# A change to a kernel

A Trainium2 kernel in raw Bass. Each change is traced through the code before it is run; then its result is given, and at the end why.

## The inputs

From the reference program:

~~~python
kernel_name = 'mk_cond_resid_d2_seqx_r4_0dcb30'
~~~

The reference program's inputs, by name, type and shape:

~~~text
x: float32 [2, 1024, 256]
cond_1024: float32 [2, 256]
L0_cond_Wx: float32 [256, 1024]
L0_cond_Wh: float32 [256, 1024]
L0_cond_b: float32 [1024]
L1_cond_weight: float32 [256, 256]
~~~

## The kernel

This version passes the check below.

~~~python
import concourse.bass as bass
from concourse import mybir
from contextlib import ExitStack
P = 128
F32 = mybir.dt.float32
ACT = mybir.ActivationFunctionType
ALU = mybir.AluOpType
def build(nc, x, cond, Wx, Wh, b, w, out):
    B, SEQ, D = x.shape
    K = D // P
    G = 4
    Q = P // G
    T = Q // B
    SETS = 2
    BODY = SETS * T
    NBLK = SEQ // T
    XL = 2
    TT = SEQ // P
    NX = B * TT
    NXT = NX * K
    I_, F_, O_, G_ = range(G)
    NU, NF = 3 * B, 2 * B
    NT = NU + NF + B
    SEL = ([(3 * bb + 1, G_, bb) for bb in range(B)] + [(3 * bb + 2, I_, bb) for bb in range(B)]
           + [(NU + 2 * bb + 1, F_, bb) for bb in range(B)] + [(NU + NF + bb, O_, bb) for bb in range(B)])
    CW, C0 = 16, 3
    WARM = 2
    XS = 64
    TM = 64
    HC = 2 * K
    ctx = ExitStack()
    with ctx:
        def sb(name, shape):
            return ctx.enter_context(nc.sbuf_tensor(name, shape, F32))
        def sem(name):
            return ctx.enter_context(nc.semaphore(name))
        wx_sb = sb("wx_sb", [P, K, G * D])
        wh_sb = sb("wh_sb", [P, K, G * D])
        bias_sb = sb("bias_sb", [P, G * D])
        ready = sb("ready", [P, HC])
        ones = sb("ones", [P, Q])
        ident = sb("ident", [P, P])
        sel = sb("sel", [P, T, NT])
        xrow = sb("xrow", [P, B, TT, D])
        xT = sb("xT", [P, K, SEQ + T, B])
        xblk = sb("xblk", [P, SETS, K, T, B])
        hst = sb("hst", [P, SETS, K, T * (Q + B)])
        hist = sb("hist", [P, SEQ, K, B])
        gates = sb("gates", [P, K, P])
        ucst = sb("ucst", [P, NU])
        cell = sb("cell", [P, K, CW])
        tanhc = sb("tanhc", [P, K, B])
        condT = sb("condT", [P, K, B])
        ysq = sb("ysq", [P, K, B])
        yscale = sb("yscale", [P, K, B])
        w_sb = sb("w_sb", [P, K, D])
        wsq = sb("wsq", [P, K, D])
        dm = sb("dm", [P, B, D])
        wmod = sb("wmod", [P, B, K, D])
        ores = sb("ores", [P, B, TT, D])
        pA = [[ctx.enter_context(nc.psum_tensor(f"pA{s}{j}", [P, 512], F32)) for j in range(K)] for s in range(SETS)]
        pT = [ctx.enter_context(nc.psum_tensor(f"pT{j}", [P, 512], F32)) for j in range(K)]
        pX = [ctx.enter_context(nc.psum_tensor(f"pX{s}", [P, 512], F32)) for s in range(2)]
        s_wx, s_wh, s_b, s_c, s_w, s_out = (sem(n) for n in ("s_wx", "s_wh", "s_b", "s_c", "s_w", "s_out"))
        s_x = [sem(f"s_x{n}") for n in range(B * XL)]
        s_ms, s_id, s_xT, s_xTc, s_scale, s_setup = (sem(n) for n in ("s_ms", "s_id", "s_xT", "s_xTc", "s_scale", "s_setup"))
        s_xb, s_fill, s_hcopied = (sem(n) for n in ("s_xb", "s_fill", "s_hcopied"))
        s_a = [sem(f"s_a{j}") for j in range(K)]
        s_sa = [sem(f"s_sa{j}") for j in range(K)]
        s_t = [sem(f"s_t{j}") for j in range(K)]
        s_u = [sem(f"s_u{j}") for j in range(K)]
        s_cell = [sem(f"s_cell{j}") for j in range(K)]
        s_kept = [sem(f"s_kept{j}") for j in range(K)]
        s_th = [sem(f"s_th{j}") for j in range(K)]
        s_h = [sem(f"s_h{j}") for j in range(K)]
        s_ysq, s_dmp, s_sqrt, s_dm, s_wm, s_xn, s_y, s_yc, s_yd = (
            sem(n) for n in ("s_ysq", "s_dmp", "s_sqrt", "s_dm", "s_wm", "s_xn", "s_y", "s_yc", "s_yd"))
        block = ctx.enter_context(nc.Block())
        def chunk(q, j):
            return slice(q * D + j * P, q * D + (j + 1) * P)
        def hcols(ls, j):
            st, t = divmod(ls % BODY, T)
            return hst[:, st, j, (Q + B) * t:(Q + B) * t + B]
        @block.sync
        def _(sp):
            for n in range(B * XL):
                bb, lo = n // XL, n % XL * (TT // XL)
                sp.dma_start(xrow[:, bb, lo:lo + TT // XL, :],
                             x[bb, lo * P:(lo + TT // XL) * P, :].rearrange("(n p) d -> p n d", p=P)).then_inc(s_x[n], 16)
                if n == 0:
                    sp.dma_start(wx_sb[:, :, :], Wx.rearrange("(k p) g -> p k g", p=P)).then_inc(s_wx, 16)
                    sp.dma_start(wh_sb[:, :, :], Wh.rearrange("(k p) g -> p k g", p=P)).then_inc(s_wh, 16)
            for n in range(NX):
                bb, tt = n // TT, n % TT
                sp.wait_ge(s_yc, n + 1)
                sp.dma_start(out[bb, tt * P:(tt + 1) * P, :], ores[:, bb, tt, :]).then_inc(s_out, 16)
            sp.wait_ge(s_out, 16 * NX)
        @block.gpsimd
        def _(pool):
            pool.memset(ident[:, :], 0.0).then_inc(s_ms, 1)
            pool.wait_ge(s_ms, 1)
            pool.affine_select(out=ident[:, :], in_=ident[:, :], compare_op=ALU.not_equal, fill=1.0,
                               base=0, pattern=[[-1, P]], channel_multiplier=1).then_inc(s_id, 1)
            pool.memset(xT[:, :, SEQ:SEQ + T, :], 0.0).then_inc(s_xb, 1)
            for n in range(HC):
                pool.memset(ready[:, n:n + 1], 0.0).then_inc(s_hcopied, 1)
            pool.wait_ge(s_xTc, NXT)
            pool.tensor_copy(xblk[:, 0, :, :, :], xT[:, :, 0:T, :]).then_inc(s_xb, 1)
            with pool.Fori(0, NBLK // SETS) as it:
                i = it * SETS
                for st in range(SETS):
                    pool.wait_ge(s_fill, i + (st + 1))
                    pool.tensor_copy(xblk[:, 1 - st, :, :, :], xT[:, :, bass.ds((i + (st + 1)) * T, T), :]).then_inc(s_xb, 1)
                    for j in range(K):
                        pool.wait_ge(s_h[j], (i + (st + 1)) * T + 1)
                    for j in range(K):
                        diag = [hst[:, n, j, :].rearrange("p (t c) -> p t c", c=Q + B)[:, :, 0:B] for n in range(SETS)]
                        pool.tensor_copy(hist[:, bass.ds((i + st) * T, T - 1), j, :], diag[st][:, 1:T, :]).then_inc(s_hcopied, 1)
                        pool.tensor_copy(hist[:, bass.ds((i + st) * T + (T - 1), 1), j, :], diag[1 - st][:, 0:1, :]).then_inc(s_hcopied, 1)
        @block.scalar
        def _(act):
            for bb in range(B):
                act.dma_start(condT[:, :, bb], cond[bb, :].rearrange("(k p) -> p k", p=P),
                              allow_slow_non_contiguous=True).then_inc(s_c, 16)
            act.wait_ge(s_setup, 1)
            act.dma_start(bias_sb[0:1, :], b.rearrange("(a n) -> a n", a=1)).then_inc(s_b, 16)
            act.dma_start(w_sb[:, :, :], w.rearrange("(k p) o -> p k o", p=P)).then_inc(s_w, 16)
            act.wait_ge(s_dmp, 1)
            act.activation(dm[:, :, :], pX[0][:, :].rearrange("p (b d) -> p b d", b=B), ACT.Sqrt).then_inc(s_sqrt, 1)
            with act.Fori(0, SEQ, BODY) as i:
                for ls in range(BODY):
                    st, t = divmod(ls, T)
                    for j in range(K):
                        act.wait_ge(s_a[j], i + (ls + 1))
                        for lo in range(0, P, TM):
                            act.activation(gates[:, j, lo:lo + TM], pA[st][j][:, lo:lo + TM], ACT.Sigmoid).then_inc(s_sa[j], 1)
                    for j in range(K):
                        act.wait_ge(s_cell[j], i + (ls + 1))
                        act.activation(tanhc[:, j, :], pT[j][:, NT + 1:NT + NF:2], ACT.Tanh, scale=2.0).then_inc(s_th[j], 1)
            for n in range(NX):
                act.wait_ge(s_y, n + 1)
                act.activation(ores[:, n // TT, n % TT, :], pX[n % 2][:, 0:D], ACT.Copy).then_inc(s_yc, 1)
        @block.tensor
        def _(pe):
            pe.wait_ge(s_id, 1)
            for n in range(NX):
                if n % (TT // XL) == 0:
                    pe.wait_ge(s_x[n // (TT // XL)], 16)
                bb, tt = n // TT, n % TT
                for k in range(K):
                    m = n * K + k
                    if m >= 2:
                        pe.wait_ge(s_xTc, m - 1)
                    pe.transpose(pX[m % 2][:, 0:P], xrow[:, bb, tt, k * P:(k + 1) * P], ident[:, :]).then_inc(s_xT, 1)
            pe.wait_ge(s_ysq, 1)
            pe.wait_ge(s_xTc, NXT)
            for bb in range(B):
                for k in range(K):
                    last = pe.matmul(pX[0][:, bb * D:(bb + 1) * D], ysq[:, k, bb:bb + 1].broadcast_to([P, P]), wsq[:, k, :],
                                     start=(k == 0), stop=(k == K - 1))
            last.then_inc(s_dmp, 1)
            def fill(st, j, part):
                for q in range(G):
                    d = pA[st][j][q * Q:(q + 1) * Q, 0:P]
                    if part == 0:
                        last = pe.matmul(d, ones[:, :], bias_sb[:, chunk(q, j)], start=True, stop=False, skip_group_check=True)
                    else:
                        last = pe.matmul(d, xblk[:, st, part - 1, :, :], wx_sb[:, part - 1, chunk(q, j)], start=False,
                                         stop=False, skip_group_check=True)
                return last
            FILLS = [(j, part) for j in range(K) for part in range(1 + K)]
            def rec(st, t, j, k, lo=0, hi=P):
                M = B * (t + 1)
                for q in range(G):
                    last = pe.matmul(pA[st][j][q * Q:q * Q + M, lo:hi], hst[:, st, k, Q * t:Q * t + M],
                                     wh_sb[:, k, q * D + j * P + lo:q * D + j * P + hi],
                                     start=False, stop=True, skip_group_check=True)
                return last
            pe.wait_ge(s_scale, 3)
            pe.wait_ge(s_xb, 2)
            for j, part in FILLS:
                last = fill(0, j, part)
            last.then_inc(s_fill, 1)
            with pe.Fori(0, SEQ, BODY) as i:
                for ls in range(BODY):
                    st, t = divmod(ls, T)
                    pe.wait_ge(s_h[0], i + (ls + 1))
                    rec(st, t, 0, 0)
                    rec(st, t, 1, 0, 0, XS)
                    pe.wait_ge(s_h[1], i + (ls + 1))
                    rec(st, t, 0, 1).then_inc(s_a[0], 1)
                    rec(st, t, 1, 0, XS, P)
                    rec(st, t, 1, 1).then_inc(s_a[1], 1)
                    for j in range(K):
                        pe.wait_ge(s_kept[j], i + (ls + 1))
                        for n in range(P // TM):
                            lo = n * TM
                            pe.wait_ge(s_sa[j], (i + ls) * (P // TM) + (n + 1))
                            last = pe.matmul(pT[j][lo:lo + TM, 0:NT], gates[:, j, lo:lo + TM], sel[:, t, :], start=True, stop=True)
                        last.then_inc(s_t[j], 1)
                    n = t - (T - len(FILLS))
                    if n >= 0:
                        if n == 0:
                            pe.wait_ge(s_xb, i // T + (st + 3))
                        last = fill(1 - st, *FILLS[n])
                        if n == len(FILLS) - 1:
                            last.then_inc(s_fill, 1)
                    for _ in range(WARM - (n >= 0)):
                        pe.matmul(pX[0][0:Q, 0:P], ones[:, :], wh_sb[:, 0, 0:P], start=True, stop=True)
            pe.wait_ge(s_wm, B * K)
            for n in range(NX):
                bb, tt = n // TT, n % TT
                pe.wait_ge(s_xn, 1)
                if n >= 2:
                    pe.wait_ge(s_yc, n - 1)
                for k in range(K):
                    xs = xT[:, k, tt * P:(tt + 1) * P, bb]
                    pe.matmul(pX[n % 2][:, 0:D], xs, wmod[:, bb, k, :], start=(k == 0), stop=False, skip_group_check=True)
                for k in range(K):
                    xs = xT[:, k, tt * P:(tt + 1) * P, bb]
                    last = pe.matmul(pX[n % 2][:, k * P:(k + 1) * P], xs, ident[:, :], start=False, stop=(k == K - 1), skip_group_check=True)
                last.then_inc(s_y, 1)
        @block.vector
        def _(dve):
            dve.memset(bias_sb[:, :], 0.0).then_inc(s_setup, 1)
            dve.memset(ones[:, :], 1.0).then_inc(s_scale, 1)
            dve.memset(hst[:, :, :, :], 0.0).then_inc(s_setup, 1)
            dve.memset(sel[:, :, :], 0.0).then_inc(s_setup, 1)
            dve.memset(cell[:, :, :], 0.0).then_inc(s_setup, 1)
            dve.memset(ucst[:, :], 0.0).then_inc(s_setup, 1)
            dve.wait_ge(s_setup, 5)
            dve.memset(ucst[:, 0:NU:3], 1.0)
            dve.memset(ucst[:, 1:NU:3], -0.5).then_inc(s_setup, 1)
            dve.wait_ge(s_id, 1)
            for n, q, bb in SEL:
                dve.tensor_copy(sel[:, :, n], ident[:, q * Q + bb:(q + 1) * Q:B])
            for n in range(NX):
                bb, tt = n // TT, n % TT
                for k in range(K):
                    m = n * K + k
                    dve.wait_ge(s_xT, m + 1)
                    dve.tensor_copy(xT[:, k, tt * P:(tt + 1) * P, bb], pX[m % 2][:, 0:P]).then_inc(s_xTc, 1)
            dve.wait_ge(s_c, 16 * B)
            dve.tensor_scalar(yscale[:, :, :], condT[:, :, :], 1.0 / D ** 0.5, None, ALU.mult).then_inc(s_yd, 1)
            dve.wait_ge(s_yd, 1)
            dve.tensor_tensor(ysq[:, :, :], yscale[:, :, :], yscale[:, :, :], ALU.mult).then_inc(s_yd, 1)
            dve.wait_ge(s_yd, 2)
            dve.wait_ge(s_w, 16)
            dve.tensor_tensor(wsq[:, :, :], w_sb[:, :, :], w_sb[:, :, :], ALU.mult).then_inc(s_ysq, 1)
            dve.wait_ge(s_wx, 16)
            dve.wait_ge(s_wh, 16)
            dve.wait_ge(s_b, 16)
            gsl = slice(G_ * D, (G_ + 1) * D)
            dve.tensor_scalar(bias_sb[:, gsl], bias_sb[:, gsl], 2.0, None, ALU.mult)
            dve.tensor_scalar(wx_sb[:, :, gsl], wx_sb[:, :, gsl], 2.0, None, ALU.mult).then_inc(s_scale, 1)
            dve.tensor_scalar(wh_sb[:, :, gsl], wh_sb[:, :, gsl], 2.0, None, ALU.mult).then_inc(s_scale, 1)
            dve.wait_ge(s_sqrt, 1)
            dve.reciprocal(dm[:, :, :], dm[:, :, :]).then_inc(s_dm, 1)
            dve.wait_ge(s_dm, 1)
            for bb in range(B):
                for k in range(K):
                    dve.scalar_tensor_tensor(out=wmod[:, bb, k, :], in0=w_sb[:, k, :], scalar=yscale[:, k, bb:bb + 1],
                                             in1=dm[:, bb, :], op0=ALU.mult, op1=ALU.mult).then_inc(s_wm, 1)
            dve.wait_ge(s_wm, B * K)
            for j in range(K):
                dve.memset(tanhc[:, j, :], 0.0).then_inc(s_kept[j], 1)
                dve.tensor_copy(hcols(0, j), condT[:, j, :]).then_inc(s_h[j], 1)
            with dve.Fori(0, SEQ, BODY) as i:
                for ls in range(BODY):
                    st, t = divmod(ls, T)
                    par = ls % 2
                    if ls == T - 1:
                        dve.wait_ge(s_hcopied, i // T * HC + HC)
                    if ls == BODY - 1:
                        dve.wait_ge(s_hcopied, i // T * HC + 2 * HC)
                    for step, j in (("u", 0), ("cell", 0), ("u", 1), ("h", 0), ("cell", 1), ("keep", 0), ("h", 1), ("keep", 1)):
                        if step == "u":
                            dve.wait_ge(s_t[j], i + (ls + 1))
                            dve.tensor_tensor_scan(cell[:, j, C0:C0 + 11:2], pT[j][:, 0:NU], ucst[:, :], 0.0,
                                                   ALU.mult, ALU.add).then_inc(s_u[j], 1)
                        elif step == "cell":
                            dve.wait_ge(s_u[j], i + (ls + 1))
                            dve.tensor_tensor_scan(pT[j][:, NT:NT + NF], pT[j][:, NU:NU + NF],
                                                   cell[:, j, C0 + 1:C0 + 11:3], 0.0, ALU.mult, ALU.add).then_inc(s_cell[j], 1)
                        elif step == "keep":
                            dve.wait_ge(s_cell[j], i + (ls + 1))
                            dve.tensor_copy(cell[:, j, C0 + 1:C0 + 8:6], pT[j][:, NT + 1:NT + NF:2]).then_inc(s_kept[j], 1)
                        else:
                            dve.wait_ge(s_th[j], i + (ls + 1))
                            dve.tensor_tensor(hcols(ls + 1, j), tanhc[:, j, :], pT[j][:, NU + NF:NT], ALU.mult).then_inc(s_h[j], 1)
            dve.wait_ge(s_hcopied, (NBLK + 1) * HC)
            dve.tensor_tensor(xT[:, :, 0:SEQ, :], xT[:, :, 0:SEQ, :], hist[:, :, :, :].rearrange("p t k b -> p k t b"),
                              ALU.add).then_inc(s_xn, 1)
_INS = ['x', 'cond_1024', 'L0_cond_Wx', 'L0_cond_Wh', 'L0_cond_b', 'L1_cond_weight']
_OUTS = [((2, 1024, 256), 'float32')]
def kernel(**inputs):
    import numpy as _np
    import concourse.bacc as _bacc
    from concourse import mybir as _mybir
    from concourse.bass_utils import run_bass_kernel_spmd as _run
    nc = _bacc.Bacc("TRN2", target_bir_lowering=False, num_devices=1)
    arrays, args = {}, []
    for name in _INS:
        a = _np.ascontiguousarray(inputs[name])
        arrays[f"in_{name}_dram"] = a
        args.append(nc.dram_tensor(f"in_{name}_dram", a.shape, _mybir.dt.from_np(a.dtype), kind="ExternalInput").ap())
    for i, (shape, dtype) in enumerate(_OUTS):
        dt = _mybir.dt.from_np(_np.dtype(dtype))
        args.append(nc.dram_tensor(f"out_{i}_dram", shape, dt, kind="ExternalOutput").ap())
    build(nc, *args)
    r = _run(nc, [arrays], core_ids=[0])
    got = tuple(r.results[0][f"out_{i}_dram"] for i in range(len(_OUTS)))
    return got[0]
~~~

## The check

Each version is built for the chip and then run in the instruction-level simulator with its race detector on. The run must end, and the outputs must be finite and agree with the reference within bounds. A version can fail by a data race, a semaphore race, a deadlock, NaN or inf, wrong values, a read of memory that it has not written, or a refusal by the build. The simulator fills memory that was never written with NaN and refuses most reads of bytes that still belong to an earlier tile.

## Change 1, to the kernel above

~~~diff
--- before.py
+++ after.py
@@ -8,22 +8,25 @@
 def build(nc, x, cond, Wx, Wh, b, w, out):
     B, SEQ, D = x.shape
     K = D // P
+    TD = 1
     G = 4
     Q = P // G
-    T = Q // B
+    T = Q // B // TD
+    ROWS = T * B
     SETS = 2
-    BODY = SETS * T
-    NBLK = SEQ // T
-    XL = 2
-    TT = SEQ // P
-    NX = B * TT
-    NXT = NX * K
+    NB = 4
+    BODY = NB * T
+    R = BODY
+    NBODY = SEQ // BODY
     I_, F_, O_, G_ = range(G)
     NU, NF = 3 * B, 2 * B
     NT = NU + NF + B
     SEL = ([(3 * bb + 1, G_, bb) for bb in range(B)] + [(3 * bb + 2, I_, bb) for bb in range(B)]
            + [(NU + 2 * bb + 1, F_, bb) for bb in range(B)] + [(NU + NF + bb, O_, bb) for bb in range(B)])
     CW, C0 = 16, 3
+    XSTEP = 1
+    YSTEPS = list(range(4, 10))
+    YDONE = YSTEPS[-1] + 1
     WARM = 2
     XS = 64
     TM = 64
@@ -41,11 +44,11 @@
         ones = sb("ones", [P, Q])
         ident = sb("ident", [P, P])
         sel = sb("sel", [P, T, NT])
-        xrow = sb("xrow", [P, B, TT, D])
-        xT = sb("xT", [P, K, SEQ + T, B])
+        xin = sb("xin", [P, D])
+        xT = sb("xT", [P, K, SEQ + R, B])
         xblk = sb("xblk", [P, SETS, K, T, B])
         hst = sb("hst", [P, SETS, K, T * (Q + B)])
-        hist = sb("hist", [P, SEQ, K, B])
+        xn = sb("xn", [P, K, B, R])
         gates = sb("gates", [P, K, P])
         ucst = sb("ucst", [P, NU])
         cell = sb("cell", [P, K, CW])
@@ -57,12 +60,12 @@
         wsq = sb("wsq", [P, K, D])
         dm = sb("dm", [P, B, D])
         wmod = sb("wmod", [P, B, K, D])
-        ores = sb("ores", [P, B, TT, D])
+        ores = sb("ores", [P, NBODY + 1, D])
         pA = [[ctx.enter_context(nc.psum_tensor(f"pA{s}{j}", [P, 512], F32)) for j in range(K)] for s in range(SETS)]
         pT = [ctx.enter_context(nc.psum_tensor(f"pT{j}", [P, 512], F32)) for j in range(K)]
         pX = [ctx.enter_context(nc.psum_tensor(f"pX{s}", [P, 512], F32)) for s in range(2)]
         s_wx, s_wh, s_b, s_c, s_w, s_out = (sem(n) for n in ("s_wx", "s_wh", "s_b", "s_c", "s_w", "s_out"))
-        s_x = [sem(f"s_x{n}") for n in range(B * XL)]
+        s_x = sem("s_x")
         s_ms, s_id, s_xT, s_xTc, s_scale, s_setup = (sem(n) for n in ("s_ms", "s_id", "s_xT", "s_xTc", "s_scale", "s_setup"))
         s_xb, s_fill, s_hcopied = (sem(n) for n in ("s_xb", "s_fill", "s_hcopied"))
         s_a = [sem(f"s_a{j}") for j in range(K)]
@@ -79,44 +82,63 @@
         def chunk(q, j):
             return slice(q * D + j * P, q * D + (j + 1) * P)
         def hcols(ls, j):
-            st, t = divmod(ls % BODY, T)
-            return hst[:, st, j, (Q + B) * t:(Q + B) * t + B]
+            blk, t = divmod(ls, T)
+            return hst[:, blk % SETS, j, (Q + B) * t:(Q + B) * t + B]
         @block.sync
         def _(sp):
-            for n in range(B * XL):
-                bb, lo = n // XL, n % XL * (TT // XL)
-                sp.dma_start(xrow[:, bb, lo:lo + TT // XL, :],
-                             x[bb, lo * P:(lo + TT // XL) * P, :].rearrange("(n p) d -> p n d", p=P)).then_inc(s_x[n], 16)
-                if n == 0:
-                    sp.dma_start(wx_sb[:, :, :], Wx.rearrange("(k p) g -> p k g", p=P)).then_inc(s_wx, 16)
-                    sp.dma_start(wh_sb[:, :, :], Wh.rearrange("(k p) g -> p k g", p=P)).then_inc(s_wh, 16)
-            for n in range(NX):
-                bb, tt = n // TT, n % TT
-                sp.wait_ge(s_yc, n + 1)
-                sp.dma_start(out[bb, tt * P:(tt + 1) * P, :], ores[:, bb, tt, :]).then_inc(s_out, 16)
-            sp.wait_ge(s_out, 16 * NX)
+            def load(body):
+                for bb in range(B):
+                    sp.dma_start(xin[bb * R:(bb + 1) * R, :], x[bb, bass.ds(body * R, R), :]).then_inc(s_x, 16)
+            def store(body):
+                for bb in range(B):
+                    sp.dma_start(out[bb, bass.ds(body * R, R), :],
+                                 ores[bb * R:(bb + 1) * R, bass.ds(body + 1, 1), :].rearrange("p o d -> p (o d)")).then_inc(s_out, 16)
+            load(0)
+            sp.dma_start(w_sb[:, :, :], w.rearrange("(k p) o -> p k o", p=P)).then_inc(s_w, 16)
+            sp.dma_start(wx_sb[:, :, :], Wx.rearrange("(k p) g -> p k g", p=P)).then_inc(s_wx, 16)
+            for body in (1, 2):
+                sp.wait_ge(s_xT, K * body)
+                load(body)
+            with sp.Fori(1, NBODY - 2) as it:
+                sp.wait_ge(s_xT, it * K + 2 * K)
+                load(it + 2)
+                sp.wait_ge(s_yc, it + 1)
+                store(it - 1)
+            sp.wait_ge(s_xT, NBODY * K)
+            load(NBODY - 1)
+            for body in range(NBODY - 3, NBODY):
+                sp.wait_ge(s_yc, body + 2)
+                store(body)
+            sp.wait_ge(s_out, 16 * B * NBODY)
         @block.gpsimd
         def _(pool):
             pool.memset(ident[:, :], 0.0).then_inc(s_ms, 1)
             pool.wait_ge(s_ms, 1)
             pool.affine_select(out=ident[:, :], in_=ident[:, :], compare_op=ALU.not_equal, fill=1.0,
                                base=0, pattern=[[-1, P]], channel_multiplier=1).then_inc(s_id, 1)
-            pool.memset(xT[:, :, SEQ:SEQ + T, :], 0.0).then_inc(s_xb, 1)
             for n in range(HC):
                 pool.memset(ready[:, n:n + 1], 0.0).then_inc(s_hcopied, 1)
-            pool.wait_ge(s_xTc, NXT)
+            pool.wait_ge(s_xTc, K)
             pool.tensor_copy(xblk[:, 0, :, :, :], xT[:, :, 0:T, :]).then_inc(s_xb, 1)
-            with pool.Fori(0, NBLK // SETS) as it:
-                i = it * SETS
-                for st in range(SETS):
-                    pool.wait_ge(s_fill, i + (st + 1))
-                    pool.tensor_copy(xblk[:, 1 - st, :, :, :], xT[:, :, bass.ds((i + (st + 1)) * T, T), :]).then_inc(s_xb, 1)
-                    for j in range(K):
-                        pool.wait_ge(s_h[j], (i + (st + 1)) * T + 1)
-                    for j in range(K):
-                        diag = [hst[:, n, j, :].rearrange("p (t c) -> p t c", c=Q + B)[:, :, 0:B] for n in range(SETS)]
-                        pool.tensor_copy(hist[:, bass.ds((i + st) * T, T - 1), j, :], diag[st][:, 1:T, :]).then_inc(s_hcopied, 1)
-                        pool.tensor_copy(hist[:, bass.ds((i + st) * T + (T - 1), 1), j, :], diag[1 - st][:, 0:1, :]).then_inc(s_hcopied, 1)
+            with pool.Fori(0, NBODY) as it:
+                for n in range(NB):
+                    st = n % SETS
+                    blk = it * NB + n
+                    pool.wait_ge(s_fill, blk + 1)
+                    if n == NB - 1:
+                        pool.wait_ge(s_xTc, it * K + 2 * K)
+                    pool.tensor_copy(xblk[:, 1 - st, :, :, :], xT[:, :, bass.ds((it * NB + (n + 1)) * T, T), :]).then_inc(s_xb, 1)
+                    for j in range(K):
+                        pool.wait_ge(s_h[j], (it * NB + (n + 1)) * T + 1)
+                    if n == 0:
+                        pool.wait_ge(s_y, it + 1)
+                    for j in range(K):
+                        diag = [hst[:, m, j, :].rearrange("p (t c) -> p t c", c=Q + B)[:, :, 0:B] for m in range(SETS)]
+                        xnj = xn[:, j, :, n * T:(n + 1) * T].rearrange("p b t -> p t b")
+                        pool.tensor_tensor(xnj[:, 0:T - 1, :], xblk[:, st, j, 0:T - 1, :],
+                                           diag[st][:, 1:T, :], ALU.add).then_inc(s_hcopied, 1)
+                        pool.tensor_tensor(xnj[:, T - 1:T, :], xblk[:, st, j, T - 1:T, :],
+                                           diag[1 - st][:, 0:1, :], ALU.add).then_inc(s_hcopied, 1)
         @block.scalar
         def _(act):
             for bb in range(B):
@@ -124,12 +146,17 @@
                               allow_slow_non_contiguous=True).then_inc(s_c, 16)
             act.wait_ge(s_setup, 1)
             act.dma_start(bias_sb[0:1, :], b.rearrange("(a n) -> a n", a=1)).then_inc(s_b, 16)
-            act.dma_start(w_sb[:, :, :], w.rearrange("(k p) o -> p k o", p=P)).then_inc(s_w, 16)
+            act.dma_start(wh_sb[:, :, :], Wh.rearrange("(k p) g -> p k g", p=P)).then_inc(s_wh, 16)
             act.wait_ge(s_dmp, 1)
             act.activation(dm[:, :, :], pX[0][:, :].rearrange("p (b d) -> p b d", b=B), ACT.Sqrt).then_inc(s_sqrt, 1)
-            with act.Fori(0, SEQ, BODY) as i:
+            def result(slot):
+                act.wait_ge(s_y, slot + 1)
+                act.activation(ores[:, bass.ds(slot, 1), :].rearrange("p o d -> p (o d)"), pX[0][:, 0:D], ACT.Copy).then_inc(s_yc, 1)
+            with act.Fori(0, NBODY) as it:
+                i = it * BODY
                 for ls in range(BODY):
                     st, t = divmod(ls, T)
+                    st %= SETS
                     for j in range(K):
                         act.wait_ge(s_a[j], i + (ls + 1))
                         for lo in range(0, P, TM):
@@ -137,23 +164,18 @@
                     for j in range(K):
                         act.wait_ge(s_cell[j], i + (ls + 1))
                         act.activation(tanhc[:, j, :], pT[j][:, NT + 1:NT + NF:2], ACT.Tanh, scale=2.0).then_inc(s_th[j], 1)
-            for n in range(NX):
-                act.wait_ge(s_y, n + 1)
-                act.activation(ores[:, n // TT, n % TT, :], pX[n % 2][:, 0:D], ACT.Copy).then_inc(s_yc, 1)
+                    if ls == YDONE:
+                        result(it)
+            result(NBODY)
         @block.tensor
         def _(pe):
+            def transposes(k):
+                pe.transpose(pX[1][:, k * P:(k + 1) * P], xin[:, k * P:(k + 1) * P], ident[:, :]).then_inc(s_xT, 1)
             pe.wait_ge(s_id, 1)
-            for n in range(NX):
-                if n % (TT // XL) == 0:
-                    pe.wait_ge(s_x[n // (TT // XL)], 16)
-                bb, tt = n // TT, n % TT
-                for k in range(K):
-                    m = n * K + k
-                    if m >= 2:
-                        pe.wait_ge(s_xTc, m - 1)
-                    pe.transpose(pX[m % 2][:, 0:P], xrow[:, bb, tt, k * P:(k + 1) * P], ident[:, :]).then_inc(s_xT, 1)
+            pe.wait_ge(s_x, 16 * B)
+            for k in range(K):
+                transposes(k)
             pe.wait_ge(s_ysq, 1)
-            pe.wait_ge(s_xTc, NXT)
             for bb in range(B):
                 for k in range(K):
                     last = pe.matmul(pX[0][:, bb * D:(bb + 1) * D], ysq[:, k, bb:bb + 1].broadcast_to([P, P]), wsq[:, k, :],
@@ -162,6 +184,8 @@
             def fill(st, j, part):
                 for q in range(G):
                     d = pA[st][j][q * Q:(q + 1) * Q, 0:P]
+                    if part > 0:
+                        d = pA[st][j][q * Q:q * Q + ROWS, 0:P]
                     if part == 0:
                         last = pe.matmul(d, ones[:, :], bias_sb[:, chunk(q, j)], start=True, stop=False, skip_group_check=True)
                     else:
@@ -177,13 +201,24 @@
                                      start=False, stop=True, skip_group_check=True)
                 return last
             pe.wait_ge(s_scale, 3)
-            pe.wait_ge(s_xb, 2)
+            pe.wait_ge(s_xb, 1)
             for j, part in FILLS:
                 last = fill(0, j, part)
             last.then_inc(s_fill, 1)
-            with pe.Fori(0, SEQ, BODY) as i:
+            LAYER = ([(k, wmod, lo) for k in range(K) for lo in range(0, D, P)] + [(k, ident, k * P) for k in range(K)])
+            def layer(n):
+                k, what, lo = LAYER[n]
+                for bb in range(B):
+                    rhs = ident[:, :] if what is ident else wmod[:, bb, k, lo:lo + P]
+                    last = pe.matmul(pX[0][bb * R:(bb + 1) * R, lo:lo + P], xn[:, k, bb, :], rhs, start=(n == 0),
+                                     stop=(n == len(LAYER) - 1), skip_group_check=True)
+                if n == len(LAYER) - 1:
+                    last.then_inc(s_y, 1)
+            with pe.Fori(0, NBODY) as it:
+                i = it * BODY
                 for ls in range(BODY):
-                    st, t = divmod(ls, T)
+                    blk, t = divmod(ls, T)
+                    st = blk % SETS
                     pe.wait_ge(s_h[0], i + (ls + 1))
                     rec(st, t, 0, 0)
                     rec(st, t, 1, 0, 0, XS)
@@ -198,28 +233,29 @@
                             pe.wait_ge(s_sa[j], (i + ls) * (P // TM) + (n + 1))
                             last = pe.matmul(pT[j][lo:lo + TM, 0:NT], gates[:, j, lo:lo + TM], sel[:, t, :], start=True, stop=True)
                         last.then_inc(s_t[j], 1)
+                    work = 0
                     n = t - (T - len(FILLS))
                     if n >= 0:
+                        work = 1
                         if n == 0:
-                            pe.wait_ge(s_xb, i // T + (st + 3))
+                            pe.wait_ge(s_xb, it * NB + (blk + 2))
                         last = fill(1 - st, *FILLS[n])
                         if n == len(FILLS) - 1:
                             last.then_inc(s_fill, 1)
-                    for _ in range(WARM - (n >= 0)):
-                        pe.matmul(pX[0][0:Q, 0:P], ones[:, :], wh_sb[:, 0, 0:P], start=True, stop=True)
-            pe.wait_ge(s_wm, B * K)
-            for n in range(NX):
-                bb, tt = n // TT, n % TT
-                pe.wait_ge(s_xn, 1)
-                if n >= 2:
-                    pe.wait_ge(s_yc, n - 1)
-                for k in range(K):
-                    xs = xT[:, k, tt * P:(tt + 1) * P, bb]
-                    pe.matmul(pX[n % 2][:, 0:D], xs, wmod[:, bb, k, :], start=(k == 0), stop=False, skip_group_check=True)
-                for k in range(K):
-                    xs = xT[:, k, tt * P:(tt + 1) * P, bb]
-                    last = pe.matmul(pX[n % 2][:, k * P:(k + 1) * P], xs, ident[:, :], start=False, stop=(k == K - 1), skip_group_check=True)
-                last.then_inc(s_y, 1)
+                    if ls == XSTEP:
+                        pe.wait_ge(s_x, it * (16 * B) + 2 * 16 * B)
+                        for k in range(K):
+                            transposes(k)
+                    if ls in YSTEPS:
+                        work = 1
+                        if ls == YSTEPS[0]:
+                            pe.wait_ge(s_hcopied, it * (NB * HC) + HC)
+                        layer(YSTEPS.index(ls))
+                    for _ in range(WARM - work):
+                        pe.matmul(pX[0 if ls < YSTEPS[0] else 1][0:Q, 3 * P:4 * P], ones[:, :], wh_sb[:, 0, 0:P], start=True, stop=True)
+            pe.wait_ge(s_hcopied, (NBODY * NB + 1) * HC)
+            for n in range(len(LAYER)):
+                layer(n)
         @block.vector
         def _(dve):
             dve.memset(bias_sb[:, :], 0.0).then_inc(s_setup, 1)
@@ -234,12 +270,13 @@
             dve.wait_ge(s_id, 1)
             for n, q, bb in SEL:
                 dve.tensor_copy(sel[:, :, n], ident[:, q * Q + bb:(q + 1) * Q:B])
-            for n in range(NX):
-                bb, tt = n // TT, n % TT
-                for k in range(K):
-                    m = n * K + k
-                    dve.wait_ge(s_xT, m + 1)
-                    dve.tensor_copy(xT[:, k, tt * P:(tt + 1) * P, bb], pX[m % 2][:, 0:P]).then_inc(s_xTc, 1)
+            dve.memset(xn[:, :, :, :], 0.0).then_inc(s_setup, 1)
+            def untangle(k, row):
+                dve.wait_ge(s_xT, row // R * K + K)
+                dve.tensor_copy(xT[:, k, bass.ds(row, R), :].rearrange("p t b -> p b t"),
+                                pX[1][:, k * P:(k + 1) * P].rearrange("p (b t) -> p b t", b=B)).then_inc(s_xTc, 1)
+            for k in range(K):
+                untangle(k, 0)
             dve.wait_ge(s_c, 16 * B)
             dve.tensor_scalar(yscale[:, :, :], condT[:, :, :], 1.0 / D ** 0.5, None, ALU.mult).then_inc(s_yd, 1)
             dve.wait_ge(s_yd, 1)
@@ -265,14 +302,12 @@
             for j in range(K):
                 dve.memset(tanhc[:, j, :], 0.0).then_inc(s_kept[j], 1)
                 dve.tensor_copy(hcols(0, j), condT[:, j, :]).then_inc(s_h[j], 1)
-            with dve.Fori(0, SEQ, BODY) as i:
+            with dve.Fori(0, NBODY) as it:
+                i = it * BODY
                 for ls in range(BODY):
-                    st, t = divmod(ls, T)
-                    par = ls % 2
-                    if ls == T - 1:
-                        dve.wait_ge(s_hcopied, i // T * HC + HC)
-                    if ls == BODY - 1:
-                        dve.wait_ge(s_hcopied, i // T * HC + 2 * HC)
+                    blk, t = divmod(ls, T)
+                    if t == T - 1:
+                        dve.wait_ge(s_hcopied, it * (NB * HC) + (blk + 1) * HC)
                     for step, j in (("u", 0), ("cell", 0), ("u", 1), ("h", 0), ("cell", 1), ("keep", 0), ("h", 1), ("keep", 1)):
                         if step == "u":
                             dve.wait_ge(s_t[j], i + (ls + 1))
@@ -288,9 +323,9 @@
                         else:
                             dve.wait_ge(s_th[j], i + (ls + 1))
                             dve.tensor_tensor(hcols(ls + 1, j), tanhc[:, j, :], pT[j][:, NU + NF:NT], ALU.mult).then_inc(s_h[j], 1)
-            dve.wait_ge(s_hcopied, (NBLK + 1) * HC)
-            dve.tensor_tensor(xT[:, :, 0:SEQ, :], xT[:, :, 0:SEQ, :], hist[:, :, :, :].rearrange("p t k b -> p k t b"),
-                              ALU.add).then_inc(s_xn, 1)
+                    if ls == XSTEP + 1:
+                        for k in range(K):
+                            untangle(k, (it + 1) * R)
 _INS = ['x', 'cond_1024', 'L0_cond_Wx', 'L0_cond_Wh', 'L0_cond_b', 'L1_cond_weight']
 _OUTS = [((2, 1024, 256), 'float32')]
 def kernel(**inputs):
~~~

### Trace

1. The hunks, in order.
- Constants: T stays 16 (32 // 2 // 1), ROWS=32, NB=4, BODY=R=64, NBODY=16; XSTEP=1, YSTEPS=4..9, YDONE=10.
- Buffers: `xrow` becomes `xin` [128,256], `xT` grows to SEQ+64 rows, `hist` becomes `xn` [P,K,B,64], `ores` becomes [P,17,256].
- Semaphores: one `s_x`. `hcols` uses `blk % SETS`.
- SP: loads and stores per body, in a loop.
- Pool: four blocks per trip; sums of x and h go into `xn`; the memset of the `xT` tail is gone.
- ACT: loads Wh; `result(slot)` copies pX[0] to `ores`.
- PE: transposes into pX[1] once per trip, `layer` into pX[0], and filler matmuls at columns 384:512 of either bank.
- DVE: memset of `xn`, `untangle` from pX[1], new `s_hcopied` values; the final addition is gone.

2. `xin` and `s_x`. Each load adds 32. PE waits for 32 before the loop, then `it * (16 * B) + 2 * 16 * B`: 64 at trip 0, 96 at trip 1, 544 at trip 15. Could a later load fill an earlier count? Load(1) follows s_xT>=2, load(2) follows 4, and load(it+2) follows 2·it+4. Body b is transposed when s_xT is 2(b+1), so each load follows both transposes of its predecessor, and PE passed its wait before those. At most one pair is in flight, and the full total is awaited. Loads are 0,1,2, then 3..15 in the loop (it=1..13), then `load(NBODY - 1)` again after s_xT>=32: 17 loads, 17·32=544. The last wait is met.

3. SP stores. Slot s holds body s-1, and s_yc reaches s+1 after slot s. `store(it - 1)` reads slot it after s_yc>=it+1. The tail stores 13, 14, 15 after 15, 16, 17, and 16+1 results are made. Can SP stall PE? In its iteration it, it first issues load(it+2), then waits for the result of trip it at ls=10. Trip it+1 needs only load(it+2), already issued. No cycle. s_out totals 32 DMAs ×16 = 512, which is the final wait.

4. pX[1]. The first transposes set s_xT=2; `untangle(k, 0)` waits for 2, so no transpose writes the bank under the read. In the loop PE transposes at ls=1, and DVE reads at ls=2 after `(it+1)*K + K`, that is 4 at trip 0 and 34 at trip 15. Do the fillers hit pX[1] during that read? At ls=1,2,3 they go to pX[0]. At ls=4 they go to pX[1], but PE has then waited s_h[0]>=i+5, made by DVE at ls=3, behind the untangle in its FIFO. Different readers never overlap the writes here.

5. pX[0]. Sqrt reads the whole bank; DVE waits s_sqrt before the first s_h, which PE waits for. `layer` writes at ls=4..9; ACT reads at ls=10 after s_y>=it+1. PE writes pX[0] again at ls=0 of the next trip, after s_h[0]>=64(it+1)+1, which needs DVE's wait on s_th from ACT at ls=63, later than the copy on ACT's FIFO. The layers after the loop are covered by the same chain, and by s_hcopied>=260.

6. Written bits of the layer. Only n=0 has start=True, on columns 0:128, once for partitions 0:64 and once for 64:128. Does n=1, columns 128:256 with start=False, add to the last trip's result? The Trainium skill's PSUM page says that a first matmul clears the bits of the whole 2 KiB bank over the quadrants it writes. So n=1 overwrites, n=2 and 3 add, and n=4 and 5 add the identity terms to 0:128 and 128:256. Fillers with start=True during ls=4..9 go to pX[1], so no bit of pX[0] is cleared in mid-group. Shapes: lhsT [128,64], rhs [128,128], output 64 partitions starting at 0 or 64: legal.

7. `xn`. Trip 0 reads it after DVE's memset: PE waits s_h, made after the memset on DVE. wmod has lost its `pe.wait_ge(s_wm, ...)`, yet DVE waits `s_wm` before its first s_h, so that removal is closed. At trip it PE waits `it * 16 + 4`: four `ready` memsets plus 16 Pool increments per trip, so all four blocks of the previous trip are in. Pool overwrites at n=0 only after `s_y` >= it+1. Trip 0 yields zeros in slot 0, which is never stored.

8. Pool's input side. s_xb is 1 after the first copy; PE waits 1, then gblk+2, which is the copy for block gblk+1. The removed tail memset is replaced by untangling rows 1024..1087 at trip 15; Pool's last copy reads 1024..1039 after s_xTc>=34 (2+32 made). For n=3 at trip 0 it waits 4 for rows 64..79, written at trip 0, ls=2. For n<3 the rows belong to a body already awaited.

9. `xblk[:, st]` read by the additions. Is it still block n's data? It was written by Pool in block n-1; the s_fill wait comes back through PE, which waited s_xb, so the write is complete. Pool overwrites that set in block n+1, behind the reads on the same queue. By the Trainium skill's GPSIMD page each core starts an instruction when its share of the previous one is finished, and both use the same partitions, so no other core's bytes are touched. No stale or early data results.

10. `hst`. At t=15 of block g DVE waits 4g+4, meaning blocks 0..g-1 are copied, before it writes t=0 of set 1-st. Pool's block g then reads t=1..15 of st and t=0 of 1-st after s_h>=(g+1)·16+1; at the end that is 1025, and 1024+1 are made. Wrap: ls=63 gives blk 4, set 0, as needed. Deadlock at PE ls=4? Pool's block 3 needs s_h>=64·it+1, which is present by then. At n=0 Pool needs s_y from ls=9, and DVE does not need that block until ls=31.

11. Other counts. `s_setup` gains an increment after DVE's wait for 5, so nothing shifts. Fills still run at t=10..15, layers at ls=4..9: no clash. `ds(body + 1, 1)` peaks at slot 16 of 17. Output row bb·64+t matches the xn column order and the store. Space shrinks overall (`xrow`, `hist` gone; `ores` is 17 KiB per partition). `it - 1` as a loop expression is new; the builder's handling is not printed and is not counted as a fault.

12. No fault followed through. The riskiest new access is the layer in pX[0] beside fillers and ACT's copy; `pX[0 if ls < YSTEPS[0] else 1]` together with the s_h chain closes it. The next is n=1 without start, closed by the whole-bank clear. The forecast is that the version will pass.

Verdict before the run: it passes the check (chance of passing: 82 in 100).

### Result

The version failed with a data race.

~~~text
RaceCondition: Single-core race (core 0)
WRITE(xblk) without proper synchronization with prior op READ(xblk) which is Pool instruction #15, but this WRITE is only synchronized with Pool instructions through #13.
Prior Instruction I-169 :  PL TensorTensor wait:S[s_y]>=R[Pool_tmp_166] out=[dt.float32@xn_set:[[256, 128], [1, 15], [64, 2]]] in=[dt.float32@xblk_set:[[128, 128], [1, 30]], dt.float32@hst_set+34:[[2176, 128], [34, 15], [1, 2]]] op=AluOpType.add  update:S[s_hcopied]++1
Current Instruction I-176 :  PL TensorCopy out=[dt.float32@xblk_set:[[128, 128], [1, 64]]] in=[dt.float32@xT_set:R[Pool_tmp_183][[4352, 128], [2176, 2], [1, 32]]]  update:S[s_xb]++1
~~~

## Trying a fix

The message sets the Pool write I-176 into set 0 of `xblk` against the Pool read I-169, instruction #15. I-169, with its `s_y` wait and `hst_set+34`, is block n=0's first addition for j=0. I-176 is block n=1's `tensor_copy` into `xblk[:, 1 - st]`. Its last wait on Pool results goes through `s_fill`, which PE raises after `s_xb`, so it covers older copies but not the additions; the order known ends at #13. Step 9 accepted queue order here. The new `tensor_tensor` lines, reading `xblk` instead of copying into `hist`, set this off. A repair must await the previous block's four additions before the copy, at every n and across trips. `s_hcopied` already counts them: 4 for `ready` plus 4 per block.

~~~diff
--- before.py
+++ after.py
@@ -128,4 +128,5 @@
                     if n == NB - 1:
                         pool.wait_ge(s_xTc, it * K + 2 * K)
+                    pool.wait_ge(s_hcopied, it * (NB * HC) + (n + 1) * HC)
                     pool.tensor_copy(xblk[:, 1 - st, :, :, :], xT[:, :, bass.ds((it * NB + (n + 1)) * T, T), :]).then_inc(s_xb, 1)
                     for j in range(K):
~~~

At n=1 of trip 0 the wait asks for 8, which includes I-169 and the other three additions; at n=0 it asks for 4, the `ready` memsets. Every counted increment belongs to an instruction already issued on Pool, so no deadlock arises, and every later one follows the wait. The same line covers the wrap between trips. The remaining risk is a second fault that this early stop hid, in the loop-expression addresses or later trips; the chains recounted there all close. Chance of passing: 86 in 100.

The patched version passed the check.

The run confirms that the added `s_hcopied` wait closes the reported pair and that no later fault stopped the check; the patched version was not run on a chip. It adds just the order that the check asks for, since all four additions of a block read the set that the copy overwrites. By the account of the chip given below, the data would be right without it, so on that account the wait serves the check alone. It gives up any overlap of the copy with those additions.

## Why change 1 failed

The message gives the rule that decides the case: for this check, issue order on Pool does not order a later write after an earlier read. In the older kernel Pool wrote `xblk` but never read it, so no such pair existed.

On a chip, every operand here starts at partition 0, so each Q7 core meets its own partitions. The Trainium skill's GPSIMD page has a core start the next instruction only after finishing its share. By that account only the checker objects (not run).

The trace in hindsight. Step 9 visited the right place and closed it wrongly: "Pool overwrites that set in block n+1, behind the reads on the same queue." That argument may spare the chip's data, but the race detector wants a completed wait, and the step never looked for one.

The code showed the custom: `pool.wait_ge(s_ms, 1)` stands between Pool's own memset and `affine_select` of `ident`, and DVE waits on its own `s_yd`. Listing the waits ahead of the n=1 copy at trip 0 shows nothing on `s_hcopied`. PE raises `s_fill` to 2 at ls=15, while the block 0 additions cannot start before `s_h` reaches 17, a value that PE first awaits at ls=16.

The same step's read-after-write half, through `s_fill` and PE's `s_xb` wait, holds, and so do the counts of step 10. Step 12 named the wrong riskiest access, and its "No fault followed through" was false for this check, as was the verdict.

To carry over. When a change makes an engine read a buffer that the same engine later overwrites, find a wait or an explicit drain before the overwrite that shows the read complete; the wait may be on the reader's own completion semaphore or through another engine that has waited for it. For a read and a later overwrite by two Pool instructions, queue order, even where it keeps the chip's data right, does not satisfy this race detector.
